# A change to a kernel

A Trainium2 kernel in raw Bass. Each change is traced through the code before it is run; then its result is given, and at the end why.

## The kernel

This version passes the check below. Parts that the changes do not touch are left out, as marked.

~~~python
from contextlib import ExitStack
import numpy as np
import concourse.bass as bass
from concourse import mybir
ALU = mybir.AluOpType
ACT = mybir.ActivationFunctionType
F32 = mybir.dt.float32
F32R = mybir.dt.float32r
BF16 = mybir.dt.bfloat16
AX_X = mybir.AxisListType.X
P = 128
HEADS = 16
BANKS, BANK = 8, 512
PAIR = 2
PAD = 32
BLOCKS, TOP_K = 16, 4
LN_EPS = 1e-5
NEG = -(2.0 ** 122)
EXP_LOW = -87.33
TAKEN = -(2.0 ** 100)
FILLER = 1.0e30
MAX_LAG = 2
LOAD_AHEAD = 6
FFN_LAG = 5
OUT_LAG = 7
def build(nc, A_x, A_ctx, A_g_xattn, A_g_ffn, A_w_router, A_b_router, A_w1T, A_b1, A_w2T, A_b2, out):
    N, S, D = A_x.shape
    HID = A_w1T.shape[1]
    HD = D // HEADS
    BLOCK = HID // BLOCKS
    KC = D // P
    HC = HID // P
    PAIRS = N // PAIR
    PIECES, PC = HC // 2, 2
    TOKS = PAIR * S
    UNITS = BLOCK // HC
    U = P // PAD
    HB = HEADS // U
    MAX_COL, LEVEL_COL, LEVELS = HD, HD + 1, U - 1
    RIDE_COL = LEVEL_COL + LEVELS
    SCALE = float(HD) ** -0.5
    HALF = S // 2
    WIDTH = HALF + S
    assert S == P and N % PAIR == 0 and HB * S == BANK and HC == 8 and BLOCKS * UNITS == P and RIDE_COL < PAD
    ctx = ExitStack()
    with ctx:
        def sb(name, shape, dt):
            return ctx.enter_context(nc.sbuf_tensor(name, shape, dt))
        def sem(name):
            return ctx.enter_context(nc.semaphore(name))
        score_banks = ctx.enter_context(nc.psum_tensor("score_banks", [P, U, BANK], F32))
        banks = [None] * U + [ctx.enter_context(nc.psum_tensor(f"bank{i}", [P, BANK], F32)) for i in range(U, BANKS)]
        ident = sb("ident", [P, P], F32)
        ident16 = sb("ident16", [P, P], BF16)
        triangle = sb("triangle", [P, P], BF16)
        place = sb("place", [P, U * (P + PAD)], BF16)
        tri = sb("tri", [P, HB, PAD], BF16)
        half_power = sb("half_power", [P, 1], F32)
        minus_one = sb("minus_one", [P, 1], F32)
        gates = sb("gates", [P, 2], F32)
        tanh_g = sb("tanh_g", [P, 2], F32)
        b2_all = sb("b2_all", [P, D], F32)
        gated_b2 = sb("gated_b2", [P, D], F32)
        br_rows = sb("br_rows", [P, 1], F32)
        adding = sb("adding", [P, PAIR, PAD], F32)
        w_router = sb("w_router", [P, KC, PAD], F32)
# ... lines 67 to 72 left out
        XS, CS, QS, VS, TS, GS = 12, 4, 2, 5, 3, 8
        x_in = sb("x_in", [P, XS, D], F32)
        c_in = sb("c_in", [P, CS, D], F32)
        stats1 = sb("stats1", [P, 2, 6], F32)
# ... lines 77 to 79 left out
        q_pad = sb("q_pad", [P, QS, HEADS, PAD], F32)
        v_pad = sb("v_pad", [P, VS, HEADS, PAD], F32)
# ... lines 82 to 103 left out
        used_all = sb("used_all", [P, 2, TOKS], BF16)
        hid = sb("hid", [P, 4, PC, TOKS], F32)
        w2_stage = hid[:].rearrange("p s c n -> p (s c n)").rearrange("p (c n) -> p c n", c=HC)
        h_high = sb("h_high", [P, 2, HC, TOKS], F32R)
        h_low = sb("h_low", [P, 2, HC, TOKS], F32R)
        y_out = sb("y_out", [P, 2, 2, D], F32)
        x_landed = [sem(f"x_landed{i}") for i in range(XS // PAIR)]
        c_landed = [sem(f"c_landed{i}") for i in range(CS // PAIR)]
        gates_landed, small_landed = sem("gates_landed"), sem("small_landed")
        b1_landed, br_landed = sem("b1_landed"), sem("br_landed")
        w_landed, W_LOADS = [sem(f"w_landed{i}") for i in range(2)], (1, HC)
        max_landed = [sem(f"max_landed{i}") for i in range(TS)]
        y_stored = [sem(f"y_stored{i}") for i in range(2)]
# ... lines 117 to 121 left out
        att_copied, x_copied, xT_high_made = sem("att_copied"), sem("x_copied"), sem("xT_high_made")
        hid_clipped, w_high_made = sem("hid_clipped"), sem("w_high_made")
        route_copied, used_made, used_copied, tanh_done = (sem(n) for n in ("route_copied", "used_made", "used_copied", "tanh_done"))
        numbers_set, filler_set = sem("numbers_set"), sem("filler_set")
        q_zeroed, q_levels_set, place_zeroed, mask_made = (sem(n) for n in (
            "q_zeroed", "q_levels_set", "place_zeroed", "mask_made"))
        x_stats, x_mean, qn_made = sem("x_stats"), sem("x_mean"), sem("qn_made")
        max_found, router_zeroed = sem("max_found"), sem("router_zeroed")
        recip_done, att_made, x2_made = (sem(n) for n in ("recip_done", "att_made", "x2_made"))
        x2_stats, x2_mean, xn_made = sem("x2_stats"), sem("x2_mean"), sem("xn_made")
        xT_low_made, hid_made, y_made = (sem(n) for n in ("xT_low_made", "hid_made", "y_made"))
        top_found, clipped_made, clipped_found, marked_made = (sem(n) for n in (
            "top_found", "clipped_made", "clipped_found", "marked_made"))
        gated_b2_made, adding_made = sem("gated_b2_made"), sem("adding_made")
        ident16_zeroed, ident16_made, ident_zeroed, ident_made = (sem(n) for n in (
            "ident16_zeroed", "ident16_made", "ident_zeroed", "ident_made"))
        triangle_zeroed, triangle_made = sem("triangle_zeroed"), sem("triangle_made")
        v_zeroed, v_ones_set, v_levels_set = sem("v_zeroed"), sem("v_ones_set"), sem("v_levels_set")
        ve1_made, rstd1_made, ve2_made, rstd2_made = (sem(n) for n in ("ve1_made", "rstd1_made", "ve2_made", "rstd2_made"))
        v_made, weighted, x2_b2_made = (sem(n) for n in ("v_made", "weighted", "x2_b2_made"))
        w_low_made, h_low_made = sem("w_low_made"), sem("h_low_made")
        HID_BANK, OUT_BANK, M0, M1 = 4, 5, 6, 7
        TAIL_TILE, TAIL_PIECE = N - OUT_LAG + 2, 2 * (N - FFN_LAG + 1)
        assert TAIL_TILE % 2 == 1 and TAIL_PIECE % 2 == 0
        def out_bank(b):
            return score_banks[:, 0] if b >= TAIL_TILE and b % 2 == 1 else banks[OUT_BANK][:]
        def hid_bank(n):
            return score_banks[:, 1] if n >= TAIL_PIECE and n % 2 == 1 else banks[HID_BANK][:]
        def landed(b):
            return b // PAIR
        def hidden_pair(i):
            p, half = divmod(i - FFN_LAG, 2)
            return (p, 2 * half) if 0 <= p < PAIRS else (None, None)
        def out_tile(i):
            return i - OUT_LAG if 0 <= i - OUT_LAG < N else None
        def router_pair(i):
            b = i - 3
            return b // PAIR if 0 <= b < N and b % PAIR == PAIR - 1 else None
        def used_pair(i):
            return router_pair(i - 1)
        FIRST, LAST = -4, N - 1 + OUT_LAG + 1
        ITERATIONS = range(FIRST, LAST + 1)
        def w_piece(n):
            turn = n % 4
            if n < 4:
                k, e = turn // 2, slice(turn % 2 * BLOCKS // 2, (turn % 2 + 1) * BLOCKS // 2)
                high, low = (t[:, k].rearrange("p c (e r) -> p e c r", e=BLOCKS)[:, e] for t in (w1_high, w1_low))
                return 0, w1_stage[:, k, e], high, low
            c = slice(turn * 2, turn * 2 + 2)
            return 1, w2_stage[:, c], w2_high[:, c], w2_low[:, c]
        def pieces_of(i):
            n = {-1: 0, 0: 2, 2: 4, 3: 6}.get(i, 8)
            return range(n, n + 2) if n < 8 else ()
        block = ctx.enter_context(nc.Block())
        @block.tensor
        def _(pe):
            def q_transposed(b):
                if b < N:
                    pe.wait_ge(qn_made, b + 1)
                if b >= MAX_LAG:
                    pe.wait_ge(max_found, b - MAX_LAG + 1)
                if b >= 4:
                    pe.wait_ge(att_made, b - 3)
                elif b >= 1:
                    pe.wait_ge(q_copied, b)
                for r in range(HB):
                    turned = pe.transpose(banks[M1][:, r * S:(r + 1) * S],
                                          q_pad[:, b % QS, r * U:(r + 1) * U].rearrange("p h d -> p (h d)"), ident[:])
                turned.then_inc(q_turned, 1)
            def k_transposed(b):
                pe.wait_ge(v_made, b + 1)
                if b >= 5:
                    pe.wait_ge(xT_high_made, b - 4)
                elif b >= 1:
                    pe.wait_ge(k_copied, b)
                for r in range(HB):
                    turned = pe.transpose(banks[M0][:, r * S:(r + 1) * S],
                                          v_pad[:, b % VS, r * U:(r + 1) * U].rearrange("p h d -> p (h d)"), ident[:])
                turned.then_inc(k_turned, 1)
            def scores(b):
                s = b % TS
                pe.wait_ge(q_copied, b + 1)
                pe.wait_ge(k_copied, b + 1)
                if b == 1:
                    pe.wait_ge(max_found, 1)
                if b >= 2:
                    pe.wait_ge(exp_done, 2 * (b - 1))
                for t in range(2):
                    for late in (1, 0):
                        for u in range(U):
                            rows = slice(u * PAD, (u + 1) * PAD)
                            for half in range(2):
                                first = (2 * half + t) * S
                                place_of = slice(half * HALF, (half + 1) * HALF)
                                start = t * WIDTH + late * HALF
                                pe.matmul(out=score_banks[place_of, u, start:start + (1 + late) * HALF],
                                          lhsT=qT[rows, s, first + late * HALF:first + (1 + late) * HALF],
                                          rhs=kT[rows, s, first:first + (1 + late) * HALF],
                                          start=t == 0 and late == 1, stop=False, tile_position=(u * PAD, half * HALF))
                for j in range(2):
                    for u in range(U):
                        rows = slice(u * PAD, (u + 1) * PAD)
                        for half in range(2):
                            per_head = score_banks[half * HALF:(half + 1) * HALF, u, 0:2 * WIDTH].rearrange(
                                "p (t g k) -> p t g k", t=2, k=HALF)
                            masked = pe.matmul(out=per_head[:, :, 0:3:2, j * PAD:(j + 1) * PAD],
                                               lhsT=place[rows, j * P:j * P + HALF],
                                               rhs=tri[rows].rearrange("p (t g) k -> p t g k", g=2),
                                               start=False, stop=j == 1, tile_position=(u * PAD, half * HALF))
                masked.then_inc(scored, 1)
# ... lines 232 to 258 left out
            def out_transposed(b):
                s = b % 2
                pr, pu = router_pair(b + 1), used_pair(b + 1)
                pe.wait_ge(att_copied, b + 1)
                pe.wait_ge(q_copied, min(b + 4, N + MAX_LAG))
                if pr is not None:
                    pe.wait_ge(clipped_made, PAIR * (pr + 1))
# ... lines 266 to 272 left out
            def x_transposed(b):
                s = b % 2
                pe.wait_ge(xn_made, b + 1)
                if b + 1 < N:
                    pe.wait_ge(att_copied, b + 2)
                else:
                    pe.wait_ge(xT_high_made, b)
                for c in range(KC):
                    turned = pe.transpose(banks[M0][:, c * S:(c + 1) * S], xn[:, s, c * P:(c + 1) * P], ident[:])
                turned.then_inc(x_turned, 1)
            def router_logits(p, i):
                if p == 0:
                    pe.wait_ge(small_landed, 16 * (KC + 1))
                pe.wait_ge(x_copied, p * PAIR + PAIR)
                pe.wait_ge(q_copied, min(i + 3, N + MAX_LAG))
                if i + 3 > N + MAX_LAG:
                    pe.wait_ge(att_made, min(i - 1, N))
# ... lines 290 to 295 left out
            def logits_transposed(p):
                if p == 0:
                    pe.wait_ge(adding_made, 1)
                pe.wait_ge(route_copied, p + 1)
                pe.matmul(out=banks[M1][:, 0:PAIR * PAD], lhsT=logitT[:], rhs=adding[:].rearrange("p t e -> p (t e)"),
                          start=True, stop=True).then_inc(route_turned, 1)
            def used_transposed(p, i):
                bank = banks[M1][:].bitcast(BF16)
                pe.wait_ge(used_made, p + 1)
                pe.wait_ge(q_copied, min(i + 3, N + MAX_LAG))
                if i + 3 > N + MAX_LAG:
                    pe.wait_ge(att_made, min(i - 1, N))
                for t in range(PAIR):
                    turned = pe.transpose(bank[:, t * S:(t + 1) * S],
                                          used[:, t].rearrange("p e r -> p (e r)"), ident16[:])
                turned.then_inc(used_turned, 1)
            def hidden(p, m):
                ps = p % 2
                if m == 0:
                    pe.wait_ge(xT_low_made, p * PAIR + PAIR)
                if m == 0 and p == 0:
                    pe.wait_ge(w_low_made, 4)
                n = PIECES * p + m
                if n > TAIL_PIECE:
                    pe.wait_ge(exp_done, 2 * N)
                    pe.wait_ge(hid_made, PC * (n - 1))
                elif n > 0:
                    pe.wait_ge(hid_made, PC * n)
                for j in range(PC):
                    c = PC * m + j
                    bank = hid_bank(n)[:, j * TOKS:(j + 1) * TOKS]
                    for k in range(KC):
                        high, low = (t[:, ps, k].rearrange("p t s -> p (t s)") for t in (xT_high, xT_low))
                        pe.matmul(out=bank, lhsT=w1_high[:, k, c], rhs=high, start=k == 0, stop=False)
                        pe.matmul(out=bank, lhsT=w1_high[:, k, c], rhs=low, start=False, stop=False)
                        made = pe.matmul(out=bank, lhsT=w1_low[:, k, c], rhs=high, start=False, stop=k == KC - 1)
                made.then_inc(hidden_made, 1)
            def ffn_out(b, half):
                p, t = divmod(b, PAIR)
                bank = out_bank(b)
                toks = slice(t * S, (t + 1) * S)
                if half == 0 and b >= TAIL_TILE:
                    pe.wait_ge(exp_done, 2 * N)
                    pe.wait_ge(y_made, b - 1)
                elif half == 0 and b >= 1:
                    pe.wait_ge(y_made, b)
                if half == 0 and b == 0:
                    pe.wait_ge(w_low_made, 8)
                if t == 0:
                    pe.wait_ge(h_low_made, PIECES * p + 2 * half + 2)
                for c in range(half * HC // 2, (half + 1) * HC // 2):
                    a, z = c == 0, c == HC - 1
                    high, low = h_high[:, p % 2, c, toks], h_low[:, p % 2, c, toks]
                    pe.matmul(out=bank[:, 0:D], lhsT=high, rhs=w2_high[:, c, :], start=a, stop=False)
                    pe.matmul(out=bank[:, 0:D], lhsT=high, rhs=w2_low[:, c, :], start=False, stop=False)
                    made = pe.matmul(out=bank[:, 0:D], lhsT=low, rhs=w2_high[:, c, :], start=False, stop=z)
                if half == 1:
                    made.then_inc(ffn_made, 1)
            pe.wait_ge(ident_made, 1)
            for i in ITERATIONS:
                pr, pu = router_pair(i), used_pair(i)
                p, m = hidden_pair(i)
                out_b = out_tile(i)
                if i + 1 == 0:
                    pe.wait_ge(mask_made, 2 * U)
                if 0 <= i + 1 < N:
                    scores(i + 1)
                if 0 <= i + 2 < N + MAX_LAG:
                    q_transposed(i + 2)
                if 0 <= i + 2 < N:
                    k_transposed(i + 2)
                if p is not None:
                    hidden(p, m)
                if out_b is not None:
                    ffn_out(out_b, 0)
                if pu is not None:
                    used_transposed(pu, i)
                if pr is not None:
                    router_logits(pr, i)
                if 0 <= i - 1 < N:
# ... lines 376 to 389 left out
        def _(act):
            def q_evacuated(b):
                act.wait_ge(q_turned, b + 1)
                act.copy(qT[:, b % TS, :], banks[M1][:]).then_inc(q_copied, 1)
            def k_evacuated(b):
                act.wait_ge(k_turned, b + 1)
                act.copy(kT[:, b % TS, :], banks[M0][:]).then_inc(k_copied, 1)
            def exponentials(b):
                act.wait_ge(rescored, b + 1)
                for half in range(2):
                    act.activation(weights[:, b % 2, half * 2 * HB:(half + 1) * 2 * HB, :].rearrange("p h q -> p (h q)"),
                                   score_banks[:, 2 * half:2 * half + 2].rearrange("p u n -> p (u n)"),
                                   ACT.Exp, scale=SCALE).then_inc(exp_done, 1)
            def out_copied(b):
                act.wait_ge(attended, b + 1)
                act.copy(oT[:, b % 2, :], banks[M0][:]).then_inc(att_copied, 1)
            def x_copies(b):
                p, t = divmod(b, PAIR)
                turned = banks[M0][:, 0:D].rearrange("p (c s) -> p c s", s=S)
                act.wait_ge(x_turned, b + 1)
                act.copy(xT[:, :, t, :], turned).then_inc(x_copied, 1)
                if t == 0 and p >= 2:
                    act.wait_ge(hidden_made, PIECES * (p - 1))
                act.copy(xT_high[:, p % 2, :, t, :], turned).then_inc(xT_high_made, 1)
            def hidden_parts(p, m):
                n = PIECES * p + m
                chunks = slice(PC * m, PC * (m + 1))
                act.wait_ge(hid_made, HC * p + PC * (m + 1))
                act.activation(h_high[:, p % 2, chunks], hid[:, n % 4], ACT.Relu)
                act.activation(hid[:, n % 4], hid[:, n % 4], ACT.Relu).then_inc(hid_clipped, 1)
            def choice(p):
                act.wait_ge(marked_made, PAIR * (p + 1))
                if p == 0:
                    act.wait_ge(numbers_set, 2)
                act.activation(used[:], marked[:].unsqueeze(3).to_broadcast([P, PAIR, BLOCKS, UNITS]), ACT.Relu,
                               scale=2.0 / TAKEN, bias=minus_one[:]).then_inc(used_made, 1)
            def weights_high(i):
                for n in pieces_of(i):
                    w, stage, high, _low = w_piece(n)
                    act.wait_ge(w_landed[w], 16 * W_LOADS[w])
                    act.copy(high, stage).then_inc(w_high_made, 1)
            act.wait_ge(x_landed[1], 16)
            act.dma_start(w1_stage[:].rearrange("p k e c r -> p k (e c r)"),
                          A_w1T.rearrange("(k p) n -> p k n", p=P)).then_inc(w_landed[0], 16)
            for i in ITERATIONS:
                pr, pu = router_pair(i), used_pair(i)
                p, m = hidden_pair(i)
                if 0 <= i + 2 < N + MAX_LAG:
                    q_evacuated(i + 2)
                if 0 <= i + 2 < N:
                    k_evacuated(i + 2)
                if pu is not None:
                    act.wait_ge(used_turned, pu + 1)
                    act.copy(used_all[:, pu % 2], banks[M1][:].bitcast(BF16)[:, 0:TOKS]).then_inc(used_copied, 1)
                if pr is not None:
                    act.wait_ge(routed, pr + 1)
                    if pr == 0:
                        act.wait_ge(br_landed, 16 * PAIR)
                    act.activation(logitT[:], banks[M1][:, 0:S], ACT.Identity, bias=br_rows[:]).then_inc(route_copied, 1)
                if 0 <= i - 1 < N:
                    out_copied(i - 1)
# ... lines 451 to 456 left out
                if p is not None:
                    hidden_parts(p, m + 1)
                if pr is not None:
                    choice(pr)
                weights_high(i)
                if i == 0:
                    act.wait_ge(gates_landed, 32)
                    act.activation(tanh_g[:], gates[:], ACT.Tanh).then_inc(tanh_done, 1)
        @block.vector
        def _(dve):
            def stats_of(source, stats, mv, s, b, stats_made, mean_made):
                dve.bn_stats(stats[:, s, :], source).then_inc(stats_made, 1)
                dve.wait_ge(stats_made, b + 1)
                dve.bn_aggr(mv[:, s, :], stats[:, s, :]).then_inc(mean_made, 1)
            def layernorm_stats(b):
                n, slot = divmod(landed(b), XS // PAIR)
                dve.wait_ge(x_landed[slot], 16 * (n + 1))
                stats_of(x_in[:, b % XS, :], stats1, mv1, b % 2, b, x_stats, x_mean)
            def normalised(b):
                s = b % 2
                dve.wait_ge(rstd1_made, b + 1)
                dve.tensor_scalar(q_pad[:, b % QS, :, 0:HD], x_in[:, b % XS, :].rearrange("p (h d) -> p h d", d=HD),
                                  mv1[:, s, 0:1], rstd1[:, s], ALU.subtract, ALU.mult).then_inc(qn_made, 1)
            def row_maximum(b):
                dve.wait_ge(scored, b + 1)
                ride = q_pad[:, (b + MAX_LAG) % QS, :, RIDE_COL].rearrange("p (t g u) -> p u t g", g=2, u=U)
                found_in = score_banks[:, :, 0:2 * WIDTH].rearrange("p u (t k) -> p u t k", k=WIDTH)
                dve.tensor_reduce(out=ride[:, :, :, 1], in_=found_in[:, :, :, HALF:WIDTH],
                                  axis=AX_X, op=ALU.max, negate=True)
                dve.tensor_reduce(out=ride[:, :, :, 0], in_=found_in[:, :, :, 0:HALF],
                                  axis=AX_X, op=ALU.max, negate=True).then_inc(max_found, 1)
            def attention_added(b):
# ... lines 489 to 491 left out
                gains = gain[:, s].rearrange("p (u r) -> p u r", u=U)
                dve.reciprocal(gains.unsqueeze(3), bank[:, :, :, HD:HD + 1]).then_inc(recip_done, 1)
                dve.wait_ge(recip_done, b + 1)
                dve.tensor_tensor(att[:].rearrange("p (r u d) -> p u r d", u=U, d=HD), bank[:, :, :, 0:HD],
                                  gains.unsqueeze(3).to_broadcast([P, U, HB, HD]), ALU.mult).then_inc(att_made, 1)
                dve.wait_ge(att_made, b + 1)
                if b == 0:
# ... lines 499 to 503 left out
            def normalised_again(b):
                s = b % 2
                dve.wait_ge(rstd2_made, b + 1)
                dve.tensor_scalar(xn[:, s], x2[:, s], mv2[:, s, 0:1], rstd2[:, s],
                                  ALU.subtract, ALU.mult).then_inc(xn_made, 1)
            def x_parts(b):
                p, t = divmod(b, PAIR)
                dve.wait_ge(xT_high_made, b + 1)
                dve.tensor_tensor(xT_low[:, p % 2, :, t, :], xT[:, :, t, :],
                                  xT_high[:, p % 2, :, t, :].bitcast(F32), ALU.subtract).then_inc(xT_low_made, 1)
            def finished(b):
                pair = b // PAIR
                dve.wait_ge(ffn_made, b + 1)
                if b % PAIR == 0 and pair >= 2:
                    dve.wait_ge(y_stored[pair % 2], 16 * (pair // 2))
                dve.wait_ge(x2_b2_made, b + 1)
                dve.scalar_tensor_tensor(y_out[:, pair % 2, b % PAIR, :], out_bank(b)[:, 0:D], tanh_g[:, 1:2],
                                         x2_b2[:, b % GS, :], ALU.mult, ALU.add).then_inc(y_made, 1)
            def hidden_masked(p, m):
                n = PIECES * p + m
                dve.wait_ge(hidden_made, n + 1)
                if n == 0:
                    dve.wait_ge(b1_landed, 16 * HC)
                    dve.wait_ge(w_low_made, 8)
                if m == 0:
                    dve.wait_ge(used_copied, p + 1)
                if n >= 4:
                    dve.wait_ge(h_low_made, n - 3)
                for j in range(PC):
                    c = PC * m + j
                    dve.scalar_tensor_tensor(hid[:, n % 4, j], hid_bank(n)[:, j * TOKS:(j + 1) * TOKS],
                                             b1_cols[:, c:c + 1], used_all[:, p % 2], ALU.add, ALU.mult
                                             ).then_inc(hid_made, 1)
            def route(p):
                bank = banks[M1][:, 0:PAIR * PAD].rearrange("p (t e) -> p t e", e=PAD)
                dve.wait_ge(route_turned, p + 1)
                for t in range(PAIR):
                    dve.max(logit_top[:, t], bank[:, t, 0:BLOCKS]).then_inc(top_found, 1)
                for t in range(PAIR):
                    dve.wait_ge(top_found, PAIR * p + t + 1)
                    dve.tensor_scalar(clipped[:, t], bank[:, t, 0:BLOCKS], logit_top[:, t, 0:1], EXP_LOW,
                                      ALU.subtract, ALU.max).then_inc(clipped_made, 1)
                for t in range(PAIR):
                    dve.wait_ge(clipped_made, PAIR * p + t + 1)
                    dve.max(found[:, t, 8 - TOP_K:], clipped[:, t]).then_inc(clipped_found, 1)
                if p >= 1:
                    dve.wait_ge(used_made, p)
                for t in range(PAIR):
                    dve.wait_ge(clipped_found, PAIR * p + t + 1)
                    dve.match_replace(out=marked[:, t], in_to_replace=found[:, t, 0:8],
                                      in_values=clipped[:, t], imm_value=TAKEN).then_inc(marked_made, 1)
            dve.memset(half_power[:], -0.5).then_inc(numbers_set, 1)
            dve.memset(minus_one[:], -1.0).then_inc(numbers_set, 1)
            dve.memset(q_pad[:], 0.0).then_inc(q_zeroed, 1)
            dve.wait_ge(q_zeroed, 1)
            for n in range(LEVELS):
                dve.memset(q_pad[0:(n + 1) * PAD, :, :, LEVEL_COL + n:LEVEL_COL + n + 1], NEG).then_inc(q_levels_set, 1)
            dve.memset(w_router[:], 0.0).then_inc(router_zeroed, 1)
            dve.memset(br_rows[:], 0.0).then_inc(router_zeroed, 1)
            dve.memset(found[:, :, 0:8 - TOP_K], FILLER).then_inc(filler_set, 1)
            dve.memset(place[:], 0.0).then_inc(place_zeroed, 1)
            dve.wait_ge(q_levels_set, LEVELS)
            dve.wait_ge(filler_set, 1)
            dve.wait_ge(numbers_set, 2)
            for i in ITERATIONS:
                pr, pu = router_pair(i), used_pair(i)
                p, m = hidden_pair(i)
                if 0 <= i - 2 < N:
# ... lines 572 to 578 left out
                if 0 <= i + 4 < N:
                    layernorm_stats(i + 4)
                if p is not None:
                    hidden_masked(p, m)
                if 0 <= i + 3 < N:
                    normalised(i + 3)
                if i == -3:
                    dve.wait_ge(place_zeroed, 1)
                    dve.wait_ge(ident16_made, 1)
                    dve.wait_ge(triangle_made, 1)
                    for u in range(U):
                        rows = slice(u * PAD, (u + 1) * PAD)
                        dve.tensor_copy(place[rows].rearrange("p (j w) -> p j w", j=U)[:, :, 0:PAD],
                                        ident16[rows, rows].unsqueeze(1).to_broadcast([PAD, U, PAD])).then_inc(mask_made, 1)
                        dve.tensor_copy(tri[rows], triangle[rows, rows].unsqueeze(1).to_broadcast([PAD, HB, PAD])
                                        ).then_inc(mask_made, 1)
                if 0 <= i - 3 < N:
                    x_parts(i - 3)
                if pr is not None:
                    route(pr)
                if p is not None:
                    hidden_masked(p, m + 1)
                if i == 1:
                    dve.wait_ge(small_landed, 16 * (KC + 1))
                    dve.wait_ge(tanh_done, 1)
                    dve.tensor_scalar(gated_b2[:], b2_all[:], tanh_g[:, 1:2], None, ALU.mult).then_inc(gated_b2_made, 1)
                    dve.wait_ge(ident_made, 1)
                    halves = ident[:].rearrange("p (t c e) -> p t c e", c=KC, e=PAD)
                    dve.tensor_tensor(adding[:], halves[:, :, 0], halves[:, :, 1], ALU.add).then_inc(adding_made, 1)
        @block.gpsimd
        def _(pool):
            def rstd_of(mv, ve, result, s, b, mean_made, ve_made, rstd_made):
                pool.wait_ge(mean_made, b + 1)
                pool.tensor_scalar(ve[:, s], mv[:, s, 1:2], LN_EPS, None, ALU.add).then_inc(ve_made, 1)
                pool.wait_ge(ve_made, b + 1)
                pool.tensor_tensor(result[:, s], ve[:, s], half_power[:], ALU.pow).then_inc(rstd_made, 1)
            def values(b):
                n, slot = divmod(landed(b), CS // PAIR)
                pool.wait_ge(c_landed[slot], 16 * (n + 1))
                pool.tensor_copy(v_pad[:, b % VS, :, 0:HD],
                                 c_in[:, b % CS, :].rearrange("p (h d) -> p h d", d=HD)).then_inc(v_made, 1)
            def causal_weights(b):
                for half in range(2):
                    w = weights[:, b % 2, half * 2 * HB:(half + 1) * 2 * HB, :]
                    pool.wait_ge(exp_done, 2 * b + half + 1)
                    pool.affine_select(out=w, in_=w, compare_op=ALU.is_ge, fill=0.0, base=0,
                                       pattern=[[0, 2 * HB], [1, S]], channel_multiplier=-1).then_inc(weighted, 1)
            def hidden_low(p, m):
                n = PIECES * p + m
                chunks = slice(PC * m, PC * (m + 1))
                pool.wait_ge(hid_clipped, n + 1)
                pool.tensor_tensor(h_low[:, p % 2, chunks], hid[:, n % 4], h_high[:, p % 2, chunks].bitcast(F32),
                                   ALU.subtract).then_inc(h_low_made, 1)
            def weights_low(i):
                for n in pieces_of(i):
                    _w, stage, high, low = w_piece(n)
                    pool.wait_ge(w_high_made, n + 1)
                    pool.tensor_tensor(low, stage, high.bitcast(F32), ALU.subtract).then_inc(w_low_made, 1)
            pool.memset(ident[:], 0.0).then_inc(ident_zeroed, 1)
            pool.wait_ge(ident_zeroed, 1)
            pool.affine_select(out=ident[:], in_=ident[:], compare_op=ALU.not_equal, fill=1.0,
                               base=0, pattern=[[-1, P]], channel_multiplier=1).then_inc(ident_made, 1)
            pool.memset(v_pad[:], 0.0).then_inc(v_zeroed, 1)
            pool.wait_ge(v_zeroed, 1)
            pool.memset(v_pad[:, :, :, MAX_COL:LEVEL_COL + LEVELS], 1.0).then_inc(v_ones_set, 1)
            pool.wait_ge(v_ones_set, 1)
            for n in range(LEVELS):
                pool.memset(v_pad[0:(n + 1) * PAD, :, :, LEVEL_COL + n:LEVEL_COL + n + 1], 0.0).then_inc(v_levels_set, 1)
            pool.wait_ge(v_levels_set, LEVELS)
            for i in ITERATIONS:
# ... lines 649 to 658 left out
                if 0 <= i + 4 < N:
                    if i + 4 == 0:
                        pool.wait_ge(numbers_set, 1)
                    rstd_of(mv1, ve1, rstd1, (i + 4) % 2, i + 4, x_mean, ve1_made, rstd1_made)
                if 0 <= i < N:
                    causal_weights(i)
                if p is not None:
                    hidden_low(p, m)
                    hidden_low(p, m + 1)
                if i == FIRST:
                    pool.memset(ident16[:], 0.0).then_inc(ident16_zeroed, 1)
                    pool.wait_ge(ident16_zeroed, 1)
                    pool.affine_select(out=ident16[:], in_=ident16[:], compare_op=ALU.not_equal, fill=1.0,
                                       base=0, pattern=[[-1, P]], channel_multiplier=1).then_inc(ident16_made, 1)
                    pool.memset(triangle[:], 0.0).then_inc(triangle_zeroed, 1)
                    pool.wait_ge(triangle_zeroed, 1)
                    pool.affine_select(out=triangle[:], in_=triangle[:], compare_op=ALU.is_ge, fill=NEG, base=0,
                                       pattern=[[-1, P]], channel_multiplier=1).then_inc(triangle_made, 1)
                weights_low(i)
        @block.sync
        def _(sync):
            def load(n):
                tiles = slice(n * PAIR, (n + 1) * PAIR)
                xs, cs = n % (XS // PAIR), n % (CS // PAIR)
                if n * PAIR >= CS:
                    sync.wait_ge(v_made, n * PAIR - CS + PAIR)
                sync.dma_start(c_in[:, cs * PAIR:(cs + 1) * PAIR, :],
                               A_ctx[tiles].rearrange("b p d -> p b d")).then_inc(c_landed[cs], 16)
                if n * PAIR >= XS:
                    sync.wait_ge(x2_made, n * PAIR - XS + PAIR)
                sync.dma_start(x_in[:, xs * PAIR:(xs + 1) * PAIR, :],
                               A_x[tiles].rearrange("b p d -> p b d")).then_inc(x_landed[xs], 16)
            def max_row(b):
                s, ride = b % TS, b + MAX_LAG
                sync.wait_ge(q_copied, ride + 1)
                for half in range(2):
                    sync.dma_start(qT[MAX_COL::PAD, s, half * 2 * S:(half + 1) * 2 * S].rearrange("p (g q) -> p g q", q=HALF),
                                   qT[RIDE_COL::PAD, ride % TS, :].rearrange("p (g f q) -> p f g q", f=2, q=HALF)[:, half]
                                   ).then_inc(max_landed[s], 16)
            load(0)
            load(1)
            sync.dma_start(gates[:, 0:1], A_g_xattn.partition_broadcast(P)).then_inc(gates_landed, 16)
            sync.dma_start(gates[:, 1:2], A_g_ffn.partition_broadcast(P)).then_inc(gates_landed, 16)
            sync.dma_start(b2_all[:], A_b2.partition_broadcast(P)).then_inc(small_landed, 16)
            sync.wait_ge(router_zeroed, 2)
            for t in range(PAIR):
                rows = slice(t * KC * PAD, t * KC * PAD + BLOCKS)
                sync.dma_start(br_rows[rows], A_b_router.rearrange("(e o) -> e o", o=1)).then_inc(br_landed, 16)
            for c in range(KC):
                sync.dma_start(w_router[:, c, 0:BLOCKS], A_w_router[c * P:(c + 1) * P, :]).then_inc(small_landed, 16)
            for i in ITERATIONS:
                if 0 <= i < N:
                    max_row(i)
                if 0 <= i < HC // 4:
                    for c in range(4 * i, 4 * i + 4):
                        sync.dma_start(w2_stage[:, c], A_w2T.rearrange("(e c r) n -> e c r n", c=HC, r=UNITS)[:, c]
                                       ).then_inc(w_landed[1], 16)
                if HC // 4 <= i < HC // 2:
                    for c in range(4 * i - HC, 4 * i - HC + 4):
                        sync.dma_start(b1_cols[:, c:c + 1], A_b1.rearrange("(e c r) -> e c r", c=HC, r=UNITS)[:, c].unsqueeze(2),
                                       allow_slow_non_contiguous=True).then_inc(b1_landed, 16)
                b = i + LOAD_AHEAD
                if b >= 2 * PAIR and b % PAIR == 0 and b < N:
                    load(b // PAIR)
                b = i - OUT_LAG - 1
                n, t = divmod(b, PAIR)
                if 0 <= b < N - PAIR and t == PAIR - 1:
                    sync.wait_ge(y_made, b + 1)
                    sync.dma_start(out[b - 1:b + 1].rearrange("b p d -> p b d"), y_out[:, n % 2]).then_inc(y_stored[n % 2], 16)
                elif N - PAIR <= b < N:
                    sync.wait_ge(y_made, b + 1)
                    sync.dma_start(out[b], y_out[:, n % 2, t]).then_inc(y_stored[n % 2], 16)
            for n, stored in enumerate(y_stored):
                last = PAIR - 1 if (PAIRS - 1) % 2 == n else 0
                sync.wait_ge(stored, 16 * (len(range(n, PAIRS, 2)) + last))
_INS = [("x", "x"), ("ctx", "ctx_1024"), ("g_xattn", "g_xattn"), ("g_ffn", "g_ffn"),
        ("w_router", "L0_ffn_w_router"), ("b_router", "L0_ffn_b_router"), ("w1T", "L0_ffn_w1"),
        ("b1", "L0_ffn_b1"), ("w2T", "L0_ffn_w2"), ("b2", "L0_ffn_b2")]
def kernel(**inputs):
# ... lines 738 to 741 left out
    for name, key in _INS:
# ... lines 743 to 745 left out
        args.append(nc.dram_tensor(f"in_{name}", a.shape, mybir.dt.from_np(a.dtype), kind="ExternalInput").ap())
    out = nc.dram_tensor("out_y", arrays["in_x"].shape, F32, kind="ExternalOutput").ap()
# ... lines 748 to 751 left out
~~~

## The check

Each version is built for the chip and then run in the instruction-level simulator with its race detector on. The run must end, and the outputs must be finite and agree with the reference within bounds. A version can fail by a data race, a semaphore race, a deadlock, NaN or inf, wrong values, a read of memory that it has not written, or a refusal by the build. The simulator fills memory that was never written with NaN and refuses most reads of bytes that still belong to an earlier tile. The race detector takes semaphore waits and drains, with what follows from them, as order. Queue order serves between TensorE's matmuls and transposes, except in the row-tile case below; on another engine it does not order a compute instruction's write after an earlier compute instruction's read, whatever the distance. It also counts as data races, when nothing orders them, two engines on one PSUM bank and 32-partition quadrant, reads included; two matmuls from different row tiles of one tiling mode into one bank and quadrant; and two Pool instructions in which different Q7 cores both read or both write the same 16 partitions, the cores being counted from each operand's start partition. A wait on an engine's compute instruction covers its earlier compute instructions. Most reads of SBUF or PSUM bytes last written under another tensor's name are refused, padding included.

## Change 1, to the kernel above

~~~diff
--- before.py
+++ after.py
@@ -22,6 +22,7 @@
 MAX_LAG = 2
 LOAD_AHEAD = 6
 FFN_LAG = 5
+WARM = 24
 OUT_LAG = 7
 def build(nc, A_x, A_ctx, A_g_xattn, A_g_ffn, A_w_router, A_b_router, A_w1T, A_b1, A_w2T, A_b2, out):
     N, S, D = A_x.shape
@@ -57,6 +58,7 @@
         tri = sb("tri", [P, HB, PAD], BF16)
         half_power = sb("half_power", [P, 1], F32)
         minus_one = sb("minus_one", [P, 1], F32)
+        scratch = sb("scratch", [P, 1], F32)
         gates = sb("gates", [P, 2], F32)
         tanh_g = sb("tanh_g", [P, 2], F32)
         b2_all = sb("b2_all", [P, D], F32)
@@ -132,6 +134,7 @@
         xT_low_made, hid_made, y_made = (sem(n) for n in ("xT_low_made", "hid_made", "y_made"))
         top_found, clipped_made, clipped_found, marked_made = (sem(n) for n in (
             "top_found", "clipped_made", "clipped_found", "marked_made"))
+        w_low_also_made = sem("w_low_also_made")
         gated_b2_made, adding_made = sem("gated_b2_made"), sem("adding_made")
         ident16_zeroed, ident16_made, ident_zeroed, ident_made = (sem(n) for n in (
             "ident16_zeroed", "ident16_made", "ident_zeroed", "ident_made"))
@@ -170,8 +173,7 @@
             c = slice(turn * 2, turn * 2 + 2)
             return 1, w2_stage[:, c], w2_high[:, c], w2_low[:, c]
         def pieces_of(i):
-            n = {-1: 0, 0: 2, 2: 4, 3: 6}.get(i, 8)
-            return range(n, n + 2) if n < 8 else ()
+            return range(2 * i, 2 * i + 2) if 0 <= i < 4 else ()
         block = ctx.enter_context(nc.Block())
         @block.tensor
         def _(pe):
@@ -314,7 +316,8 @@
                 if m == 0:
                     pe.wait_ge(xT_low_made, p * PAIR + PAIR)
                 if m == 0 and p == 0:
-                    pe.wait_ge(w_low_made, 4)
+                    pe.wait_ge(w_low_made, 2)
+                    pe.wait_ge(w_low_also_made, 2)
                 n = PIECES * p + m
                 if n > TAIL_PIECE:
                     pe.wait_ge(exp_done, 2 * N)
@@ -340,7 +343,8 @@
                 elif half == 0 and b >= 1:
                     pe.wait_ge(y_made, b)
                 if half == 0 and b == 0:
-                    pe.wait_ge(w_low_made, 8)
+                    pe.wait_ge(w_low_made, 4)
+                    pe.wait_ge(w_low_also_made, 4)
                 if t == 0:
                     pe.wait_ge(h_low_made, PIECES * p + 2 * half + 2)
                 for c in range(half * HC // 2, (half + 1) * HC // 2):
@@ -352,17 +356,24 @@
                 if half == 1:
                     made.then_inc(ffn_made, 1)
             pe.wait_ge(ident_made, 1)
+            for n in range(WARM):
+                pe.transpose(banks[HID_BANK][:, 0:P], ident[:], ident[:])
             for i in ITERATIONS:
                 pr, pu = router_pair(i), used_pair(i)
                 p, m = hidden_pair(i)
                 out_b = out_tile(i)
                 if i + 1 == 0:
                     pe.wait_ge(mask_made, 2 * U)
+                first = i < FFN_LAG
+                if first and 0 <= i + 2 < N:
+                    q_transposed(i + 2)
+                if i < 0 <= i + 2:
+                    k_transposed(i + 2)
                 if 0 <= i + 1 < N:
                     scores(i + 1)
-                if 0 <= i + 2 < N + MAX_LAG:
+                if not first and i + 2 < N + MAX_LAG:
                     q_transposed(i + 2)
-                if 0 <= i + 2 < N:
+                if i >= 0 and i + 2 < N:
                     k_transposed(i + 2)
                 if p is not None:
                     hidden(p, m)
@@ -428,6 +439,11 @@
                     w, stage, high, _low = w_piece(n)
                     act.wait_ge(w_landed[w], 16 * W_LOADS[w])
                     act.copy(high, stage).then_inc(w_high_made, 1)
+            for n in range(2):
+                tiles = slice(n * PAIR, (n + 1) * PAIR)
+                act.dma_start(c_in[:, tiles, :], A_ctx[tiles].rearrange("b p d -> p b d")).then_inc(c_landed[n], 16)
+            act.wait_ge(numbers_set, 2)
+            act.activation(scratch[:], half_power[:], ACT.Exp)
             act.wait_ge(x_landed[1], 16)
             act.dma_start(w1_stage[:].rearrange("p k e c r -> p k (e c r)"),
                           A_w1T.rearrange("(k p) n -> p k n", p=P)).then_inc(w_landed[0], 16)
@@ -470,7 +486,7 @@
                 dve.bn_aggr(mv[:, s, :], stats[:, s, :]).then_inc(mean_made, 1)
             def layernorm_stats(b):
                 n, slot = divmod(landed(b), XS // PAIR)
-                dve.wait_ge(x_landed[slot], 16 * (n + 1))
+                dve.wait_ge(x_landed[slot], 16 * (n + 1 + (slot == 0 and b > 0)))
                 stats_of(x_in[:, b % XS, :], stats1, mv1, b % 2, b, x_stats, x_mean)
             def normalised(b):
                 s = b % 2
@@ -519,12 +535,18 @@
                 dve.wait_ge(x2_b2_made, b + 1)
                 dve.scalar_tensor_tensor(y_out[:, pair % 2, b % PAIR, :], out_bank(b)[:, 0:D], tanh_g[:, 1:2],
                                          x2_b2[:, b % GS, :], ALU.mult, ALU.add).then_inc(y_made, 1)
+            def weights_low(i):
+                for n in pieces_of(i)[1:]:
+                    _w, stage, high, low = w_piece(n)
+                    dve.wait_ge(w_high_made, n + 1)
+                    dve.tensor_tensor(low, stage, high.bitcast(F32), ALU.subtract).then_inc(w_low_also_made, 1)
             def hidden_masked(p, m):
                 n = PIECES * p + m
                 dve.wait_ge(hidden_made, n + 1)
                 if n == 0:
                     dve.wait_ge(b1_landed, 16 * HC)
-                    dve.wait_ge(w_low_made, 8)
+                    dve.wait_ge(w_low_made, 4)
+                    dve.wait_ge(w_low_also_made, 4)
                 if m == 0:
                     dve.wait_ge(used_copied, p + 1)
                 if n >= 4:
@@ -554,7 +576,7 @@
                                       in_values=clipped[:, t], imm_value=TAKEN).then_inc(marked_made, 1)
             dve.memset(half_power[:], -0.5).then_inc(numbers_set, 1)
             dve.memset(minus_one[:], -1.0).then_inc(numbers_set, 1)
-            dve.memset(q_pad[:], 0.0).then_inc(q_zeroed, 1)
+            dve.memset(q_pad[:, :, :, HD:], 0.0).then_inc(q_zeroed, 1)
             dve.wait_ge(q_zeroed, 1)
             for n in range(LEVELS):
                 dve.memset(q_pad[0:(n + 1) * PAD, :, :, LEVEL_COL + n:LEVEL_COL + n + 1], NEG).then_inc(q_levels_set, 1)
@@ -562,6 +584,15 @@
             dve.memset(br_rows[:], 0.0).then_inc(router_zeroed, 1)
             dve.memset(found[:, :, 0:8 - TOP_K], FILLER).then_inc(filler_set, 1)
             dve.memset(place[:], 0.0).then_inc(place_zeroed, 1)
+            dve.wait_ge(place_zeroed, 1)
+            dve.wait_ge(ident16_made, 1)
+            dve.wait_ge(triangle_made, 1)
+            for u in range(U):
+                rows = slice(u * PAD, (u + 1) * PAD)
+                dve.tensor_copy(place[rows].rearrange("p (j w) -> p j w", j=U)[:, :, 0:PAD],
+                                ident16[rows, rows].unsqueeze(1).to_broadcast([PAD, U, PAD])).then_inc(mask_made, 1)
+                dve.tensor_copy(tri[rows], triangle[rows, rows].unsqueeze(1).to_broadcast([PAD, HB, PAD])
+                                ).then_inc(mask_made, 1)
             dve.wait_ge(q_levels_set, LEVELS)
             dve.wait_ge(filler_set, 1)
             dve.wait_ge(numbers_set, 2)
@@ -582,22 +613,13 @@
                     hidden_masked(p, m)
                 if 0 <= i + 3 < N:
                     normalised(i + 3)
-                if i == -3:
-                    dve.wait_ge(place_zeroed, 1)
-                    dve.wait_ge(ident16_made, 1)
-                    dve.wait_ge(triangle_made, 1)
-                    for u in range(U):
-                        rows = slice(u * PAD, (u + 1) * PAD)
-                        dve.tensor_copy(place[rows].rearrange("p (j w) -> p j w", j=U)[:, :, 0:PAD],
-                                        ident16[rows, rows].unsqueeze(1).to_broadcast([PAD, U, PAD])).then_inc(mask_made, 1)
-                        dve.tensor_copy(tri[rows], triangle[rows, rows].unsqueeze(1).to_broadcast([PAD, HB, PAD])
-                                        ).then_inc(mask_made, 1)
                 if 0 <= i - 3 < N:
                     x_parts(i - 3)
                 if pr is not None:
                     route(pr)
                 if p is not None:
                     hidden_masked(p, m + 1)
+                weights_low(i)
                 if i == 1:
                     dve.wait_ge(small_landed, 16 * (KC + 1))
                     dve.wait_ge(tanh_done, 1)
@@ -630,7 +652,7 @@
                 pool.tensor_tensor(h_low[:, p % 2, chunks], hid[:, n % 4], h_high[:, p % 2, chunks].bitcast(F32),
                                    ALU.subtract).then_inc(h_low_made, 1)
             def weights_low(i):
-                for n in pieces_of(i):
+                for n in pieces_of(i)[:1]:
                     _w, stage, high, low = w_piece(n)
                     pool.wait_ge(w_high_made, n + 1)
                     pool.tensor_tensor(low, stage, high.bitcast(F32), ALU.subtract).then_inc(w_low_made, 1)
@@ -638,7 +660,15 @@
             pool.wait_ge(ident_zeroed, 1)
             pool.affine_select(out=ident[:], in_=ident[:], compare_op=ALU.not_equal, fill=1.0,
                                base=0, pattern=[[-1, P]], channel_multiplier=1).then_inc(ident_made, 1)
-            pool.memset(v_pad[:], 0.0).then_inc(v_zeroed, 1)
+            pool.memset(ident16[:], 0.0).then_inc(ident16_zeroed, 1)
+            pool.memset(triangle[:], 0.0).then_inc(triangle_zeroed, 1)
+            pool.wait_ge(ident16_zeroed, 1)
+            pool.affine_select(out=ident16[:], in_=ident16[:], compare_op=ALU.not_equal, fill=1.0,
+                               base=0, pattern=[[-1, P]], channel_multiplier=1).then_inc(ident16_made, 1)
+            pool.wait_ge(triangle_zeroed, 1)
+            pool.affine_select(out=triangle[:], in_=triangle[:], compare_op=ALU.is_ge, fill=NEG, base=0,
+                               pattern=[[-1, P]], channel_multiplier=1).then_inc(triangle_made, 1)
+            pool.memset(v_pad[:, :, :, HD:], 0.0).then_inc(v_zeroed, 1)
             pool.wait_ge(v_zeroed, 1)
             pool.memset(v_pad[:, :, :, MAX_COL:LEVEL_COL + LEVELS], 1.0).then_inc(v_ones_set, 1)
             pool.wait_ge(v_ones_set, 1)
@@ -665,15 +695,6 @@
                 if p is not None:
                     hidden_low(p, m)
                     hidden_low(p, m + 1)
-                if i == FIRST:
-                    pool.memset(ident16[:], 0.0).then_inc(ident16_zeroed, 1)
-                    pool.wait_ge(ident16_zeroed, 1)
-                    pool.affine_select(out=ident16[:], in_=ident16[:], compare_op=ALU.not_equal, fill=1.0,
-                                       base=0, pattern=[[-1, P]], channel_multiplier=1).then_inc(ident16_made, 1)
-                    pool.memset(triangle[:], 0.0).then_inc(triangle_zeroed, 1)
-                    pool.wait_ge(triangle_zeroed, 1)
-                    pool.affine_select(out=triangle[:], in_=triangle[:], compare_op=ALU.is_ge, fill=NEG, base=0,
-                                       pattern=[[-1, P]], channel_multiplier=1).then_inc(triangle_made, 1)
                 weights_low(i)
         @block.sync
         def _(sync):
@@ -695,8 +716,9 @@
                     sync.dma_start(qT[MAX_COL::PAD, s, half * 2 * S:(half + 1) * 2 * S].rearrange("p (g q) -> p g q", q=HALF),
                                    qT[RIDE_COL::PAD, ride % TS, :].rearrange("p (g f q) -> p f g q", f=2, q=HALF)[:, half]
                                    ).then_inc(max_landed[s], 16)
-            load(0)
-            load(1)
+            for b in range(PAIR):
+                sync.dma_start(x_in[:, b, :], A_x[b]).then_inc(x_landed[0], 16)
+            sync.dma_start(x_in[:, PAIR:2 * PAIR, :], A_x[PAIR:2 * PAIR].rearrange("b p d -> p b d")).then_inc(x_landed[1], 16)
             sync.dma_start(gates[:, 0:1], A_g_xattn.partition_broadcast(P)).then_inc(gates_landed, 16)
             sync.dma_start(gates[:, 1:2], A_g_ffn.partition_broadcast(P)).then_inc(gates_landed, 16)
             sync.dma_start(b2_all[:], A_b2.partition_broadcast(P)).then_inc(small_landed, 16)
~~~

### Trace

1. Hunks in order.
- `WARM = 24`; new SBUF tile `scratch` [P,1] F32; new semaphore `w_low_also_made`.
- `pieces_of(i)`: pieces 2i, 2i+1 for i in 0..3 (before: at i = -1, 0, 2, 3).
- PE `hidden` and `ffn_out`: `w_low_made` 4/8 become 2+2 and 4+4 over two semaphores.
- PE: 24 transposes of `ident` into bank 4. `q_transposed` moves before `scores` while i < 5; `k_transposed` moves before it while i < 0.
- ACT: issues the first two `c_in` loads and a dummy Exp into `scratch`.
- DVE `layernorm_stats`: threshold `16 * (n + 1 + (slot == 0 and b > 0))`.
- DVE: new `weights_low` for odd pieces; waits in `hidden_masked`; `q_pad` memset only from column HD; the `place`/`tri` copies move before the loop.
- Pool: even pieces only; `ident16`/`triangle` built before the loop; `v_pad` memset only from HD.
- SP: `load(0)`, `load(1)` become three x DMAs, two of them on `x_landed[0]`.

2. Warm-up transposes. They write `banks[HID_BANK][:, 0:P]` after `pe.wait_ge(ident_made, 1)`, so `ident` is complete. The next writer of bank 4 is `hidden(0, 0)` at i = 5, on the same engine, with `start=k == 0`. DVE reads bank 4 only after `hidden_made >= 1`. PE write order suffices; no reader or other engine touches the bank meanwhile.

3. PE reorder: can it deadlock? At i = -2: q(0), k(0). At i = -1: q(1) waits `qn_made >= 2` and `q_copied >= 1`; then k(1); then scores(0) waits q_copied and k_copied >= 1, both from the previous trip. At i = 0: q(2) waits `max_found >= 1`, from scores(0) issued at i = -1. At i = 2: q(4) waits `max_found >= 3` (scores(2) was issued at i = 1) and `att_made >= 1` (tile 0). No wait names the scores that now follow in the same trip. At i = 5 `first` ends: q(6) came at i = 4 and q(7) comes at i = 5 after scores(6), so no tile is skipped when N exceeds 6. The numeric value of N is not printed; for a longer sequence the count closes. The lines of `attention_added` and the shifted scores left out are not altered.

4. M1 reuse under the reorder. `q_transposed` keeps its own waits on `att_made` or `q_copied`. Scores write `score_banks` (0 to 3), not M1 or M0, so swapping those calls does not change which write precedes which in a transposition bank.

5. Weight pieces. Pieces 0, 1 at i = 0 and 2, 3 at i = 1 are w1; 4, 5 at i = 2 and 6, 7 at i = 3 are w2. ACT still makes all eight highs in order, `w_high_made` 1..8. Pool waits 2i+1 and DVE waits 2i+2. PE needs pieces 0..3 for `hidden(0, 0)`: two from each engine, matching 2 and 2. The output needs 4 and 4, also matching.
The `hid` alias of `w2_stage`: `hidden_masked(0, 0)` writes it only after 4 of each count, and each low read follows its high read of the same piece. Thus both readers have finished, and ACT is covered through them.

6. Does DVE block in `weights_low(2)`, waiting `w_high_made >= 6`? ACT gives it at the end of trip 2, after its exponentials. DVE has by then issued everything earlier in trip 2, `row_maximum` among the unprinted lines of that trip's start. SP issues the last w2 loads at i = 1 after `max_row(1)`, which needs `q_copied >= 4`, tile 3, transposed at PE i = 1. `choice` first runs at i = 4, after all pieces. No printed cycle appears; `shifted_scores` is left out.

7. Narrower memsets. `normalised(b)` writes `q_pad[:, b % QS, :, 0:HD]` for b = 0 and 1 before `qn_made` lets PE read each slot; the remaining columns are zeroed. For b = N, N+1 the slots hold older tiles' data. `values(b)` likewise fills `v_pad` columns 0:HD before `v_made`. Nothing unwritten is read.

8. Masks. Pool posts `ident16_made` and `triangle_made` before its loop, each after waiting for its zeroing. DVE waits both, and `place_zeroed`, then makes 8 increments of `mask_made`, equal to `2 * U`. Pool waits on nothing from DVE before that point, so no loop of waits forms.

9. ACT prologue. `half_power` is read after `numbers_set >= 2`; `scratch` is written and never read. The two c DMAs use separate semaphores `c_landed[0]` and `c_landed[1]`. SP's `load(2)` increments `c_landed[0]` next only after `v_made >= 2`, and Pool waited for 16 before that. So thresholds 16, 32 remain unambiguous. The tile and semaphore growth is trivial.

10. Now x. SP issues `x_in[:, 0]` and then `x_in[:, 1]`, each `.then_inc(x_landed[0], 16)`, with no wait between. DVE at b = 0: slot 0, n = 0, `b > 0` false, threshold 16. At b = 1 the threshold is 32. At b = 2, slot 1, it is 16 with a single DMA. At b = 12, slot 0, n = 1, it is 48 = 32 + 16, and `load(6)` is held by `x2_made >= 2`, which follows the wait for 32. Only b = 0 is in question.

11. Does 16 at b = 0 mean that tile 0 landed? The two DMAs together can post 32 in the same semaphore. The Trainium skill, on DMA, says completion is not FIFO per issuing engine, and that two DMAs in flight on one semaphore can fill each other's count, so the wait passes before the first transfer has fully landed; it asks for one semaphore per in-flight slot. A mixture of both DMAs' increments can satisfy `x_landed[0] >= 16` while tile 0 is still being written.
The instruction behind it is `dve.bn_stats(stats[:, s, :], source)` on `x_in[:, 0]`. No other wait of DVE before it concerns the x loads. The suspicion follows through to a failure: different increments can meet this wait.

12. Comparison inside the kernel. `gates_landed` has two DMAs and its wait is 32; `small_landed` waits for KC + 1 loads, `w_landed[1]` for HC, `b1_landed` for HC. These are totals, which any completion order meets identically. The threshold at b = 0 is a partial count of two unordered increments, so that closing argument does not cover it.

13. Weighing. Steps 2 to 9 show no fault in the printed lines. Step 11 has an ambiguous semaphore wait at DVE's first tile, independent of timing as a matter of ordering. It is also an unordered read of `x_in[:, 0]`, but the root is the wait that either DMA's increments can meet, so the semaphore race is ranked first. Values could still come out right if the DMAs happen to finish in order. The forecast is a semaphore race on `x_landed[0]`.

Verdict before the run: it fails with a semaphore race (chance of passing: 14 in 100).

### Result

The version failed with a semaphore race.

~~~text
SemaphoreRace: DVE (I-12449) waits for semaphore $100 x_landed0 >= 16, which can be met by SP (I-16463) (incremented it to 16) and also by SP (I-16464) (incremented it to 32): on hardware the wait may pass after either.
~~~

## Trying a fix

Step 11 found it: I-16463 and I-16464 are SP's loads of tiles 0 and 1, both on `x_landed[0]`; DVE's I-12449 waits for 16 of their 32. Tile 0 needs its own semaphore; waiting for 32 would tie its statistics to tile 1's load and drop the split's purpose.

~~~diff
--- before.py
+++ after.py
@@ -111,4 +111,5 @@
         y_out = sb("y_out", [P, 2, 2, D], F32)
         x_landed = [sem(f"x_landed{i}") for i in range(XS // PAIR)]
+        x_first_landed = sem("x_first_landed")
         c_landed = [sem(f"c_landed{i}") for i in range(CS // PAIR)]
         gates_landed, small_landed = sem("gates_landed"), sem("small_landed")
@@ -487,5 +488,8 @@
             def layernorm_stats(b):
                 n, slot = divmod(landed(b), XS // PAIR)
-                dve.wait_ge(x_landed[slot], 16 * (n + 1 + (slot == 0 and b > 0)))
+                if b == 0:
+                    dve.wait_ge(x_first_landed, 16)
+                else:
+                    dve.wait_ge(x_landed[slot], 16 * (n + 1))
                 stats_of(x_in[:, b % XS, :], stats1, mv1, b % 2, b, x_stats, x_mean)
             def normalised(b):
@@ -718,5 +722,5 @@
                                    ).then_inc(max_landed[s], 16)
             for b in range(PAIR):
-                sync.dma_start(x_in[:, b, :], A_x[b]).then_inc(x_landed[0], 16)
+                sync.dma_start(x_in[:, b, :], A_x[b]).then_inc(x_landed[0] if b else x_first_landed, 16)
             sync.dma_start(x_in[:, PAIR:2 * PAIR, :], A_x[PAIR:2 * PAIR].rearrange("b p d -> p b d")).then_inc(x_landed[1], 16)
             sync.dma_start(gates[:, 0:1], A_g_xattn.partition_broadcast(P)).then_inc(gates_landed, 16)
~~~

Each early wait now has one DMA that can meet it: tile 0 through `x_first_landed`, tile 1 through `x_landed[0]` at 16. Tile 12 waits for 32, and `load(6)` is held by `x2_made >= 2`, after the wait for 16. The cost is one semaphore. The remaining risk is a hidden fault in left-out lines, such as what `w1_stage` aliases or DVE's order of attention and row maximum; it looks modest. Chance of passing: 86 in 100.

The patched version passed the check.

The pass confirms that the message went away once tile 0 had its own semaphore, and that no second fault showed; it proves no other hunk alone, and the patched version was not run on a chip. The patch cures the fault and adds no order beyond it: tile 0's statistics still need not wait for tile 1's load. It gives up one semaphore. The forecast's doubts about `w1_stage` and DVE's order rested on left-out lines.

## Why change 1 failed

A wait for part of a semaphore's total names no DMA when several in flight may add to it. The rule is in the message, and the Trainium skill's DMA page backs it. A chip would be exposed too: the page reports stale reads seen on trn2 from this arrangement; this kernel was not run on a chip. Before the change, `load(0)` brought both tiles in one DMA, so 16 had one source.

The trace in hindsight. The forecast was right. Step 11 decided it, with the thresholds of step 10, and step 12 rightly separated total waits from the partial one. Step 6 leaned on left-out lines: the place of `row_maximum` in the trip and `shifted_scores` are not printed; step 3 left N open. The patched version keeps the PE reorder, the split weight pieces, the narrower memsets and the moved masks, so those doubts of steps 2 to 9 close as far as the check goes.

To carry over. When one load is split into several DMAs on one semaphore, check each wait for less than their total: without a wait between the DMAs, any of them can meet it, so a tile needed early wants its own semaphore.
